# A change to a kernel

A Trainium2 kernel in raw Bass. Each change is traced through the code before it is run; then its result is given, and at the end why.

## The inputs

From the reference program:

~~~python
kernel_name = 'mk_gnn_resnorm_d4_gnn_r16_52db4a'
~~~

The reference program's inputs, by name, type and shape:

~~~text
x: float32 [6250, 64]
src: int32 [200000]
dst: int32 [200000]
edge_attr_32: float32 [200000, 32]
edge_weight: float32 [200000]
L0_gnn_W1: float32 [64, 256]
L0_gnn_al1: float32 [4, 64]
L0_gnn_ar1: float32 [4, 64]
L0_gnn_b1: float32 [4, 64]
L0_gnn_W2: float32 [64, 256]
L0_gnn_al2: float32 [4, 64]
L0_gnn_ar2: float32 [4, 64]
L0_gnn_b2: float32 [4, 64]
L1_gnn_W0: float32 [64, 64]
L1_gnn_b0: float32 [64]
L1_gnn_W1: float32 [64, 64]
L1_gnn_b1: float32 [64]
L1_gnn_W2: float32 [64, 64]
L1_gnn_b2: float32 [64]
L1_gnn_Wf: float32 [256, 64]
L1_gnn_bf: float32 [64]
L3_gnn_W1: float32 [64, 64]
L3_gnn_b1: float32 [64]
L3_gnn_We1: float32 [32, 64]
L3_gnn_be1: float32 [64]
L3_gnn_bias1: float32 [64]
L3_gnn_W2: float32 [64, 64]
L3_gnn_b2: float32 [64]
L3_gnn_We2: float32 [32, 64]
L3_gnn_be2: float32 [64]
L3_gnn_bias2: float32 [64]
L3_gnn_g1: float32 [64]
L3_gnn_beta1: float32 [64]
L3_gnn_g2: float32 [64]
L3_gnn_beta2: float32 [64]
~~~

## The kernel

This version passes the check below. Parts that the changes do not touch are left out, as marked.

~~~python
import math
import numpy as np
import concourse.bass as bass
from concourse import mybir
from contextlib import ExitStack
F32 = mybir.dt.float32
I32 = mybir.dt.int32
F16 = mybir.dt.float16
BF16 = mybir.dt.bfloat16
ALU = mybir.AluOpType
ACT = mybir.ActivationFunctionType
AX = mybir.AxisListType
N = 6250
# ... lines 14 to 21 left out
WG = 5
# ... lines 23 to 25 left out
NT = BN // 2
T = N // NT
B = N // BN
# ... lines 29 to 38 left out
EF = ED + 2
EC3 = CH * EF
AGG = F + 1
QC = 1 + 2 * F
# ... lines 43 to 45 left out
TH = T // 2
NSL = 3
UNIT = 6
LOW = 2048.0
# ... lines 50 to 58 left out
STEPS = 8
# ... lines 60 to 67 left out
def build(nc, a):
    ctx = ExitStack()
    with ctx:
# ... lines 71 to 80 left out
        adj_w_d = dram("adj_w_d", [NGR, P, 2, 2, TH, GN], F16)
# ... lines 82 to 114 left out
        seg_t = new(EF, N)
# ... lines 116 to 224 left out
        we = new(EF, QC)
# ... lines 226 to 231 left out
        colm = new(NT, 4, T)
        top[0] = max(top[0], fixed)
        hout = new(NT, T, F)
        per_node = new(NT, T, QC)
# ... lines 236 to 240 left out
        x_two = new(NT, T, F).bitcast(F16)
        sq = new(NT, T, F)
        x_one = new(NT, T, F).bitcast(F16)
        slot_off = [top[0] + i * (NG * T * GN // 2 + 6) for i in range(2)]
        top[0] += 2 * (NG * T * GN // 2 + 6)
        def weight_slot(off):
            return at(off, P, NG * T * GN // 2).bitcast(F16).rearrange("p (g l t n) -> p g l t n", g=NG, l=2, n=GN)
        def count_slot(off):
            return at(off, P, NG * T * GN // 2).bitcast(F16).rearrange("p (g t n) -> p g t n", g=NG, n=GN)
        w_slots = [weight_slot(o) for o in (slot_off[0], slot_off[1], seg_off)]
        c_slots = [count_slot(o) for o in (slot_off[0], slot_off[1], low_off)]
        extra = at(seg_off, 2 * F, N)
        assert top[0] <= SB, top[0]
        bank = [ctx.enter_context(nc.psum_tensor(f"bank{i}", [P, 512], F32)) for i in range(8)]
        def bc(ap, axis, n):
            v = ap.unsqueeze(axis)
            shape = list(v.shape)
            shape[axis] = n
            return v.to_broadcast(shape)
        S = {}
        def s(name):
            if name not in S:
                S[name] = sem(name)
            return S[name]
        for names in (
            "dve_step hi_evacuated prep_step consts_made pool_const  idx_here msg_ready edges_loaded heads_loaded weights_loaded x_loaded rec_stored "
            "ptr_rows_here ptr_back items_out items_back xT_loaded "
            "wgat_loaded el_psum table_made table_stored er_stored "
            "onehot_made keys_made pen_made rows_weighted adj_psum adj_evacuated ov_loaded ov_onehot ov_weighted ov_psum ov_added "
            "ov_stored logits_made exp_made win_psum ga_keys ga_pen win_evac "
# ... lines 271 to 277 stand in the diff
        rec_loaded = [sem(f"rec_loaded{i}") for i in range(NG)]
        rec_used = [sem(f"rec_used{i}") for i in range(NG)]
        gathered = [sem(f"gathered{i}") for i in range(RING)]
        msg_stored = [sem(f"msg_stored{i}") for i in range(RING)]
        rows_loaded = [sem(f"rows_loaded{i}") for i in range(NG)]
        er_loaded = {g: sem(f"er_loaded{g}") for g in (0, 2)}
        top_stored = [sem(f"top_stored{i}") for i in range(2)]
        adj_loaded = [sem(f"adj_loaded{i}") for i in range(NG)]
        adj_used = [sem(f"adj_used{i}") for i in range(NG)]
        adj_stored = [sem(f"adj_stored{i}") for i in range(3)]
        cv_loaded = [sem(f"cv_loaded{i}") for i in range(NSL)]
        cv_used = [sem(f"cv_used{i}") for i in range(NSL)]
        block = ctx.enter_context(nc.Block())
        def edge_rows(dram_ap, off):
            return dram_ap[bass.ds(off, CAP), :].rearrange("(p c) f -> p (c f)", c=CH)
        def nodes(dram_ap):
            return dram_ap.rearrange("(t p) f -> p t f", p=NT)
        def flat(ap):
            k = len(ap.shape) - 1
            if k == 1:
                return ap
            names = "abcde"[:k]
            return ap.rearrange(f"p {' '.join(names)} -> p ({' '.join(names)})")
        def wait_reg(eng, semaphore, value):
            eng.wait_ge(semaphore, value)
            eng.sem_inc(s(f"passed_{'sp' if eng is nc.sync else 'pool'}"), 1)
# ... lines 304 to 338 left out
        def halves(n):
            return (0, 1) if way(n) > 0 else (1, 0)
        def half(h):
            return slice(h * TH, (h + 1) * TH)
# ... lines 343 to 346 left out
        PREP = {name: i + 1 for i, name in enumerate(("wgat_cleared", "v_made", "ptr_rows_wanted", "ew_max", "ew_top", "idx_made", "ptr_made", "rec_made", "items_made", "pace_made"))}
# ... lines 348 to 383 left out
        def logit_weights_sync(sp):
            for l in range(2):
                sp.dma_start(wv[:, l, :], a[f"L0_gnn_W{l + 1}"]).then_inc(s("weights_loaded"), 16)
                for i, n in enumerate(("al", "ar")):
# ... lines 388 to 441 left out
        def windows_stored(sp, layer):
            sp.wait_ge(s("agg_stored"), 16 * B * (layer + 1))
# ... lines 444 to 446 left out
        ADJ = (tuple(range(0, NG, 2)), tuple(range(1, NG, 2)))
        ADJ_BASE = (0, B * len(ADJ[0]))
        def groups_before(layer, b, i):
            return b * len(ADJ[layer]) + (ADJ_BASE[layer] + i)
        def windows_before(layer, b, n):
            return b * (len(ADJ[layer]) * WG) + (ADJ_BASE[layer] * WG + n)
        def built_before(layer, g):
            return sum(1 for x in ADJ[layer] if x < g)
        def built_through(layer, g):
            return built_before(layer, g + 1) if g >= 0 else built_before(layer, g + 1 + NG) - len(ADJ[layer])
        def per_group(layer):
            return len(ADJ[layer]) * WG // NG
        def cycle(layer):
            return len(ADJ[layer]) * WG
        def steps_of(layer, g):
            return range(per_group(layer) * g, per_group(layer) * (g + 1))
        def owner(layer, n):
            return ADJ[layer][(n % cycle(layer)) // WG], n % WG
        def step_group(layer, x, w):
            return (built_before(layer, x) * WG + w) // per_group(layer)
        def keys_due(layer, g):
            return [x for x in range(NG) if g == (min(x, step_group(layer, x, 0)) if x in ADJ[layer] else x)]
        def keys_through(layer, g):
            order = [x for h in range(NG) for x in keys_due(layer, h)]
            return order.index(g) + 1
        def records_done(layer, g):
# ... lines 473 to 478 stand in the diff
            return seg_t[:, bass.ds(group * GN, GN)]
        def summed_with(layer, g):
# ... lines 481 to 486 stand in the diff
        gat_v = bank[4][0:NT, 0:4 * H]
        def none_before(b, n):
            return isinstance(b, int) and b == 0 and n < 0
        def former_group(g):
            return next(x for x in range(g - 1, g - NG - 1, -1) if (x % NG) % GS == g % GS)
        def wait_some(eng, semaphore, value):
            if not (isinstance(value, int) and value <= 0):
                eng.wait_ge(semaphore, value)
        def stage_stores(layer, b, slot):
            return b * 32 + 32 * sum(B for l in range(layer) if slot < len(ADJ[l]))
        LOADS = 16 * WG
        ROWS = 16 * WG
        ER_PART = {0: 2, 2: 3}
        AHEAD = 1
        def adj_window(d, group, node):
            return d[bass.ds(group, 1), :, :, bass.ds(node, WN)].rearrange("a p t n -> p (a t) n")
        def weight_window(group, node, i):
            return adj_w_d[bass.ds(group, 1), :, i // 2, i % 2, :, bass.ds(node, WN)].rearrange("a p t n -> p (a t) n")
        def item(eng, row, k, top_):
            return eng.value_load(items[0:1, bass.ds(k + row * NW, 1)], min_val=0, max_val=top_)
        def adj_overflow_sync(sp):
            count = sp.value_load(n_items, min_val=0, max_val=NW)
            with sp.If(count > 0):
                sp.wait_ge(s("ov_cleared"), 1)
                with sp.Fori(0, NGR) as group:
                    sp.dma_start(adj_k_d[bass.ds(group, 1), :, :, :].rearrange("a p t n -> p (a t n)"), zeros).then_inc(s("ov_zeroed"), 16)
# ... lines 513 to 570 left out
        def conv_weights_sync(sp):
            q = s("conv_w")
# ... lines 573 to 579 left out
            for i, n in enumerate(("L1_gnn_b0", "L1_gnn_b1", "L1_gnn_b2", "L1_gnn_bf", "L3_gnn_b1", "L3_gnn_b2", "L3_gnn_bias1", "L3_gnn_bias2",
                                   "L3_gnn_g1", "L3_gnn_beta1", "L3_gnn_g2", "L3_gnn_beta2")):
                sp.dma_start(bconv[:, i, :], a[n].unsqueeze(0).to_broadcast([P, F])).then_inc(q, 16)
            for i in range(2):
                sp.dma_start(we[0:ED, 1 + i * F:1 + (i + 1) * F], a[f"L3_gnn_We{i + 1}"]).then_inc(q, 16)
# ... lines 585 to 597 left out
        def conv_sync(sp, n):
            for i, u in batches(sp):
                b = block_of(n, i, u)
                for at_, half in enumerate(halves(n) if n < 3 else (0,)):
                    piece = u * (2 if n < 3 else 1) + at_
# ... lines 603 to 607 left out
                    if n < 3:
                        if n == 0 and slot == 2 and first(i):
                            sp.wait_ge(s("pn_psum"), B)
                        for g in range(NG):
                            sp.dma_start(flat(w_slots[slot][:, g]), adj_w_d[bass.ds(b * NG + g, 1), :, half, :, :, :].rearrange("g p l t n -> p (g l t n)")).then_inc(cv_loaded[slot], 16)
# ... lines 613 to 618 left out
        def _(sp):
# ... lines 620 to 634 left out
            for h in range(2):
                sp.wait_ge(s("cv_done"), 7 + h)
                sp.dma_start(nodes(a["out"])[:, half(h), :], x_sb[:, half(h), :]).then_inc(s("out_stored"), 16)
            sp.wait_ge(s("out_stored"), 32)
# ... lines 639 to 721 left out
        def prep_vector(d):
# ... lines 723 to 757 left out
            v.tensor_scalar(ews[:, 2:3], ews[:, 3:4], LOW / EWS, None, ALU.mult)
            d.drain()
            v.tensor_scalar(ews[:, 1:2], ews[:, 0:1], 1.0 / LOW, None, ALU.mult)
# ... lines 761 to 838 left out
        def pace_vector(d):
# ... lines 840 to 844 left out
            scale = float(STEPS) / WG
            behind = PER_BLOCK - STEPS * LEAD + HEAD
            v.tensor_scalar(pace_f[:, 1:2], pace_f[:, 0:1], scale, float(STEPS * NGR + behind), ALU.mult, ALU.add)
            d.drain()
            v.tensor_scalar(pace_f[:, 0:1], pace_f[:, 0:1], scale, float(behind), ALU.mult, ALU.add)
# ... lines 850 to 940 left out
        def weight_parts(d, parts, total):
            whole = total.rearrange("p (h t n) -> p h t n", h=2, n=WN)
            for h in range(2):
                v.tensor_scalar(parts[:, h, 0], whole[:, h], 1.0 / LOW, None, ALU.mult)
            d.drain()
            for h in range(2):
                v.scalar_tensor_tensor(parts[:, h, 1], parts[:, h, 0], -LOW, whole[:, h], ALU.mult, ALU.add)
        def win_vector(d, layer):
            ng = NG * B * layer
            def low_part(b, n):
# ... lines 951 to 956 left out
                for h in range(2):
                    last = v.scalar_tensor_tensor(parts[:, h, 1], parts[:, h, 0], -LOW, whole[:, h], ALU.mult, ALU.add)
# ... lines 959 to 1029 left out
        def adj_overflow_vector(d):
            d.wait_ge(s("win_evac"), NGR * 2)
            count = d.value_load(n_items, min_val=0, max_val=NW)
            with d.If(count > 0):
# ... lines 1034 to 1037 left out
                with d.Fori(0, count) as k:
# ... lines 1039 to 1045 left out
                    for h in range(2):
                        v.scalar_tensor_tensor(whole[:, h], ov_w[:, h, 0], LOW, ov_w[:, h, 1], ALU.mult, ALU.add)
# ... lines 1048 to 1061 left out
                    sg = seg_t[:, bass.ds(win * WN, WN)]
# ... lines 1063 to 1108 left out
            e = gat_v.rearrange("p (t k) -> p t k", k=2 * H)
            v.tensor_copy(xt_two[:, :, F + 1:XC], e[:, :, 0:H])
            v.tensor_copy(er_sb[:, bass.ds(b * 2, 2), :], e[:, :, H:2 * H])
        def redo_vector(d, layer):
            count = d.value_load(n_items, min_val=0, max_val=NW)
            with d.If(count > 0):
                if layer == 1:
                    d.drain().then_inc(s("redo_cleared"), 1)
                    d.wait_ge(s("redo_x"), 16)
                with d.Fori(0, B) as b:
                    k = b + layer * B
                    d.wait_ge(s("redo_den"), k + 1)
                    reciprocals(d)
                    d.drain().then_inc(s("redo_rec"), 1)
                    d.wait_ge(s("redo_psum"), k + 1)
                    normalise(d)
                    d.drain().then_inc(s("redo_y"), 1)
                    if layer == 0:
                        d.wait_ge(s("redo_tanh"), k + 1)
                    heads_sum(d)
                    if layer == 1:
                        add_heads(d, b)
                        d.drain().then_inc(s("redo_made"), 1)
                    else:
                        d.drain().then_inc(s("redo_h"), 1)
                        mean(d)
# ... lines 1135 to 1144 stand in the diff
            rows = x_sb[:, t, :]
            v.tensor_reduce(colm[:, 0, t], rows, AX.X, ALU.add)
            d.drain()
            v.tensor_scalar(colm[:, 0, t], colm[:, 0, t], 1.0 / F, None, ALU.mult)
            d.drain()
            v.tensor_tensor(rows, rows, bc(colm[:, 0, t], 2, F), ALU.subtract)
            d.drain()
            v.tensor_tensor(sq[:, t, :], rows, rows, ALU.mult)
            d.drain()
            v.tensor_reduce(colm[:, 1, t], sq[:, t, :], AX.X, ALU.add)
            d.drain()
            v.tensor_scalar(colm[:, 1, t], colm[:, 1, t], 1.0 / F, LN_EPS, ALU.mult, ALU.add)
            d.drain().then_inc(s("ln_var"), 1)
            d.wait_ge(s("ln_std"), ln_count[0])
            v.reciprocal(colm[:, 3, t], colm[:, 2, t])
            d.drain()
            v.tensor_tensor(rows, rows, bc(colm[:, 3, t], 2, F), ALU.mult)
            d.drain()
        def per_node_weights_vector(d):
            d.wait_ge(s("conv_w"), CONV_W)
            v.memset(we[0:ED, 0:1], 0.0)
            v.memset(we[ED:EF, :], 0.0)
            d.drain()
            v.tensor_copy(we[ED:EF, 0:1], ident[ED:EF, EF - 1:EF])
            v.tensor_tensor(we[ED:ED + 1, 1:QC], bsum[ED:ED + 1, 0, :], bsum[ED:ED + 1, 1, :], ALU.add)
            d.drain().then_inc(s("we_made"), 1)
            for i in range(2):
                v.scalar_tensor_tensor(aggs[:, i * F:(i + 1) * F], bconv[:, 8 + i, :], -1.0, bconv[:, 8 + i, :], ALU.mult, ALU.max)
            d.drain()
            for i in range(2):
                v.tensor_reduce(xmax[:, i:i + 1], aggs[:, i * F:(i + 1) * F], AX.X, ALU.max)
            d.drain()
            v.scalar_tensor_tensor(xmax[:, 2:3], xmax[:, 0:1], float(math.ceil(math.sqrt(N))), xmax[:, 1:2], ALU.mult, ALU.add)
            d.drain()
            v.tensor_scalar(xmax[:, 2:3], xmax[:, 2:3], 1e-30, None, ALU.max)
            d.drain()
            power_of_two(d, xmax[:, 3:4], xmax[:, 2:3])
            over_power(scl[:, 5, 0:1], xmax[:, 3:4], XTOP)
# ... lines 1183 to 1192 stand in the diff
            d.drain().then_inc(s("ln_var"), 1)
            ln_count[0] += 1
            d.wait_ge(s("ln_std"), ln_count[0])
            v.reciprocal(colm[:, 3, :], colm[:, 2, :])
            d.drain()
            v.tensor_tensor(dinv, colm[:, 3, :], colm[:, 0, :], ALU.mult)
            d.drain()
        def top_scale(d, n):
            if n == 0:
                v.tensor_reduce(xmax[0:NT, 0:1], dinv, AX.X, ALU.max)
                d.drain()
                v.tensor_scalar(xmax[0:NT, 0:1], xmax[0:NT, 0:1], math.sqrt(F), None, ALU.mult)
            else:
                v.tensor_reduce(xmax[0:NT, 0:1], colm[:, 0, 0:B], AX.X, ALU.max)
            d.drain().then_inc(s("top_x"), 1)
            k = n + 2
            d.wait_ge(s("top_xt"), k)
            v.tensor_reduce(xmax[0:1, 1:2], bank[6][0:1, 0:NT], AX.X, ALU.max)
            d.drain()
            v.tensor_scalar(xmax[0:1, 1:2], xmax[0:1, 1:2], 1e-30, None, ALU.max)
            d.drain().then_inc(s("top_x"), 1)
            d.wait_ge(s("top_xb"), k)
            v.tensor_copy(xmax[:, 2:3], bank[6][:, 256:257])
            d.drain()
            power_of_two(d, xmax[:, 3:4], xmax[:, 2:3])
            over_power(scl[:, n, 0:1], xmax[:, 3:4], XTOP)
            v.tensor_scalar(scl[:, n, 1:2], xmax[:, 3:4], 2.0 ** -XTOP, ews[:, 2:3], ALU.mult, ALU.mult)
            d.drain()
        def parts_half(d, n, x_in, t):
            up = scl[0:NT, n, 0:1]
            v.tensor_scalar(x_one[:, t, 0:F], x_in[:, t, :], up, None, ALU.mult)
            d.drain()
            v.scalar_tensor_tensor(x_one[:, t, F:2 * F], x_in[:, t, :], up, x_one[:, t, 0:F], ALU.mult, ALU.subtract)
            d.drain().then_inc(s("x_hl"), 1)
        def parts_vector(d, n, x_in):
            top_scale(d, n)
            for h in halves(n):
                parts_half(d, n, x_in, half(h))
        def ones_of(n):
            return x_alt if n == 3 else x_one
        LN_BLOCKS = 3
        def layer_norm_block(d, b, n, into):
# ... lines 1235 to 1237 left out
            v.tensor_reduce(colm[:, 0, t2], rows, AX.X, ALU.add)
            d.drain()
            v.tensor_scalar(colm[:, 0, t2], colm[:, 0, t2], 1.0 / F, None, ALU.mult)
            d.drain()
            v.tensor_tensor(rows, rows, bc(colm[:, 0, t2], 2, F), ALU.subtract)
# ... lines 1243 to 1245 left out
            v.tensor_reduce(colm[:, 1, t2], yc, AX.X, ALU.add)
            d.drain()
            v.tensor_scalar(colm[:, 1, t2], colm[:, 1, t2], 1.0 / F, LN_EPS, ALU.mult, ALU.add)
            d.drain().then_inc(s("ln_var"), 1)
            d.wait_ge(s("ln_std"), b + (count + 1))
            v.reciprocal(colm[:, 3, t2], colm[:, 2, t2])
            d.drain()
            v.tensor_tensor(rows, rows, bc(colm[:, 3, t2], 2, F), ALU.mult)
# ... lines 1254 to 1266 left out
        def conv_vector(d, n, x_in, x_out):
# ... lines 1268 to 1282 left out
            def post(b, par, k, foremost=False):
# ... lines 1284 to 1291 left out
                if n < 3:
# ... lines 1293 to 1299 left out
                    if n < 2:
                        v.tensor_tensor(x_out[:, t2, :], yc, dv, ALU.mult)
                        d.drain()
                        v.tensor_reduce(colm[:, 0, bass.ds(b, 1)], x_out[:, t2, :].rearrange("p t f -> p (t f)"), AX.X, ALU.max)
# ... lines 1304 to 1307 left out
                else:
                    l = n - 4
                    v.tensor_tensor(yc, y, per_node[:, t2, 1 + l * F:1 + (l + 1) * F], ALU.add)
# ... lines 1311 to 1344 left out
            if n in (2, 3):
                d.drain().then_inc(s("x_hl"), 1)
# ... lines 1347 to 1350 left out
            if n in (2, 3):
                d.drain().then_inc(s("x_hl"), 1)
# ... lines 1353 to 1376 left out
            v.tensor_tensor(stat[:, 4, :], stat[:, 4, :], bconv[0:NT, 8 + 2 * l, :], ALU.mult)
            d.drain()
            v.tensor_tensor(stat[:, 1, :], stat[:, 1, :], stat[:, 4, :], ALU.mult)
            d.drain()
            v.tensor_tensor(stat[:, 1, :], bconv[0:NT, 9 + 2 * l, :], stat[:, 1, :], ALU.subtract)
            d.drain()
        def batch_norm_half(d, z, t):
            v.tensor_tensor(z[:, t, :], z[:, t, :], bc(stat[:, 4, :], 1, TH), ALU.mult)
            d.drain()
            v.tensor_tensor(z[:, t, :], z[:, t, :], bc(stat[:, 1, :], 1, TH), ALU.add)
            d.drain()
        @block.vector
        def _(d):
            logit_weights_vector(d)
            ptr_vector(d)
            prep_vector(d)
            d.sem_inc(s("dve_step"), HEAD)
            items_vector(d)
            pace_vector(d)
            d.wait_ge(s("items_back"), 32)
            win_vector(d, 0)
            win_overflow_vector(d, 0)
            redo_vector(d, 0)
            d.drain().then_inc(s("table_made"), 1)
            win_vector(d, 1)
            adj_overflow_vector(d)
# ... lines 1403 to 1414 stand in the diff
            v.tensor_scalar(own_w[:, 0:NT], ident[0:NT, 0:NT], ews[0:NT, 1:2], None, ALU.mult)
            v.tensor_copy(own_c[:, 0:NT], ident[0:NT, 0:NT])
            v.tensor_copy(wcc[0:F, 0, :], ident[0:F, 0:F])
            v.tensor_copy(wcc[F:2 * F, 0, :], ident[F:2 * F, F:2 * F])
            for n in (3, 4):
                v.memset(scl[:, n, 0:1], 4096.0)
                v.memset(scl[:, n, 1:2], 1.0 / 4096.0)
            d.drain().then_inc(s("cv_done"), 1)
            conv_vector(d, 0, xin, hout)
            parts_vector(d, 1, hout)
            d.drain().then_inc(s("cv_done"), 1)
            conv_vector(d, 1, hout, xin)
            parts_vector(d, 2, xin)
            d.drain().then_inc(s("cv_done"), 1)
            conv_vector(d, 2, xin, None)
            d.sem_inc(s("low_free"), 1)
            v.memset(extra, 0.0)
            d.drain().then_inc(s("cv_done"), 1)
            extra_vector(d, 3)
            conv_vector(d, 3, None, x_sb)
            ln_count[0] += 2 * B
            clear_sums(d)
            d.drain().then_inc(s("cv_done"), 1)
            extra_vector(d, 4)
            conv_vector(d, 4, None, hout)
            batch_norm_factors(d, 0)
            for h in halves(5):
                batch_norm_half(d, hout, half(h))
                parts_half(d, 5, hout, half(h))
# ... lines 1444 to 1449 left out
            for h in range(2):
                t = half(h)
# ... lines 1452 to 1456 left out
        mm = nc.tensor.matmul
        def prep_tensor(pe):
# ... lines 1459 to 1461 left out
            for t in range(T):
                last = mm(bank[7][0:NT, t * 2 * H:(t + 1) * 2 * H], lhsT=xT_sb[:, t * NT:(t + 1) * NT], rhs=vw[:, 0, :], start=True, stop=True)
            last.then_inc(s("el_psum"), 1)
            pe.wait_ge(s("prep_step"), PREP["ew_max"])
            mm(bank[6][0:1, 0:P], lhsT=ews[:, 3:4], rhs=ident, start=True, stop=True).then_inc(s("top_xt"), 1)
            pe.wait_ge(s("prep_step"), PREP["ew_top"])
            mm(bank[6][:, 256:257], lhsT=ones[0:1, :], rhs=ews[0:1, 2:3], start=True, stop=True).then_inc(s("top_xb"), 1)
        def seg_mms(out, ef_slot, w, oh):
            for c in range(CH):
                last = mm(out, lhsT=ef_sl[:, ef_slot, w, c * EF:(c + 1) * EF], rhs=oh[:, c, :], start=(c == 0), stop=(c == CH - 1))
            return last
        def adj_window_mms(slot, wb, cb):
            for c in range(CH):
                for i in range(2):
                    mm(wb, lhsT=row_oh[:, slot, c, i, :], rhs=col_oh[:, slot, c, :], start=(c == 0 and i == 0), stop=(c == CH - 1 and i == 1))
            for c in range(CH):
                last = mm(cb, lhsT=row_oh[:, slot, c, 2, :], rhs=col_oh[:, slot, c, :], start=(c == 0), stop=(c == CH - 1))
            return last
        def top_mms(nw):
            for i in range(-(-nw // TW)):
                k = min(TW, nw - i * TW) * WH
                last = mm(bank[5][0:k, i * P:(i + 1) * P], lhsT=top_e[:, i * TW * WH:i * TW * WH + k], rhs=ident, start=True, stop=True)
            return last
        def diag_mms(nw):
            for i in range(-(-nw // TW)):
                k = min(TW, nw - i * TW) * WH
                last = mm(bank[5][:, 2 * P + i * TW * WH:2 * P + i * TW * WH + k], lhsT=ones[0:k, :], rhs=diag[0:k, i, 0:k], start=True, stop=True)
            return last
        def agg_mms(out, g, w):
            for c in range(CH):
                last = mm(out, lhsT=rows_sl[:, g, w, c, 0:AGG], rhs=grh[:, g, w * CH + c, :], start=(c == 0), stop=(c == CH - 1))
# ... lines 1493 to 1565 left out
        def head_slices():
            for half in range(2):
                for h in range(H):
                    yield half * H + h, h, gst[:, h, half * NT:(half + 1) * NT]
        def den_mms():
            for k, h, part_ in head_slices():
                last = mm(gat_den[:, k:k + 1], lhsT=part_, rhs=wgat[:, h, F:AGG], start=True, stop=True)
            return last
        def gat_mms():
            for k, h, part_ in head_slices():
                last = mm(gat_sum[:, k * F:(k + 1) * F], lhsT=part_, rhs=wgat[:, h, 0:F], start=True, stop=True)
            return last
        def transpose_mm():
            return mm(gat_tr, lhsT=hm.rearrange("p i f -> p (i f)"), rhs=ident[0:NT, 0:NT], start=True, stop=True)
        def logit_mm():
            return mm(gat_v, lhsT=hT, rhs=vw_two, start=True, stop=True)
        def redo_tensor(pe, layer):
            count = pe.value_load(n_items, min_val=0, max_val=NW)
            with pe.If(count > 0):
                with pe.Fori(0, B) as b:
                    k = b + layer * B
                    pe.wait_ge(s("redo_loaded"), k * 16 + 16)
                    den_mms().then_inc(s("redo_den"), 1)
                    pe.wait_ge(s("redo_rec"), k + 1)
                    gat_mms().then_inc(s("redo_psum"), 1)
                    if layer == 0:
                        pe.wait_ge(s("redo_h"), k + 1)
                        transpose_mm().then_inc(s("redo_hT"), 1)
                        pe.wait_ge(s("redo_hTc"), k + 1)
# ... lines 1595 to 1603 stand in the diff
        def by_group(out):
            return out.rearrange("p (g n) -> p g n", n=GN)
        def weighted_mms(out, n, slot, half, t):
            first_, tile = half == halves(n)[0] and t == 0, half * TH + t
            mm(by_group(out), lhsT=x_one[:, tile, :], rhs=w_slots[slot][0:NT, :, 0, t, :], start=first_, stop=False)
            return mm(by_group(out), lhsT=x_two[:, tile, :], rhs=w_slots[slot][0:NT, :, 1, t, :], start=False, stop=False)
        def count_mms(out, n, slot, t, stop=False):
            return mm(by_group(out), lhsT=ones_of(n)[:, t, :], rhs=c_slots[slot][0:NT, :, t, :], start=t == 0, stop=stop)
        def top_scale_tensor(pe, n):
            if n >= 3:
                return
            k = n
            pe.wait_ge(s("top_x"), 2 * k + 1)
            mm(bank[6][0:1, 0:NT], lhsT=xmax[0:NT, 0:1], rhs=ident[0:NT, 0:NT], start=True, stop=True).then_inc(s("top_xt"), 1)
            pe.wait_ge(s("top_x"), 2 * k + 2)
            mm(bank[6][:, 256:257], lhsT=ones[0:1, :], rhs=xmax[0:1, 1:2], start=True, stop=True).then_inc(s("top_xb"), 1)
        def extra_tensor(pe, n):
            count = pe.value_load(n_items, min_val=0, max_val=NW)
            with pe.If(count > 0):
                pe.wait_ge(s("cv_done"), n + 1)
                with pe.Fori(0, B) as b:
                    k = b + (n - 3) * B
                    pe.wait_ge(s("ex_loaded"), k * 16 + 16)
                    pe.wait_ge(s("ex_done"), k)
                    for t in range(T):
                        last = count_mms(bank[6][:, 0:BN], n, 0, t, t == T - 1)
                    last.then_inc(s("ex_psum"), 1)
                pe.wait_ge(s("ex_done"), (n - 2) * B)
                if kept(n):
                    pe.wait_ge(s("ex_again"), 16 * (n - 3))
        def conv_tensor(pe, n):
            two = n == 0
            def product(k):
                pe.wait_ge(s("cv_aggc"), k + 1)
                pe.wait_ge(s("cv_ev"), k)
                for half in range(2):
                    last = mm(bank[2][0:NT, half * F:(half + 1) * F], lhsT=aggs[:, half * NT:(half + 1) * NT],
                              rhs=wconv[:, n, :] if n < 3 else wcc[:, n - 3, :], start=True, stop=True)
                last.then_inc(s("cv_y"), 1)
            def transposes(par, k):
                pe.wait_ge(s("cv_ev"), k + 1)
                for i in range(2 if two else 1):
                    for half in range(2):
                        last = mm(bank[3 + i][0:F, half * NT:(half + 1) * NT], lhsT=xd[:, par, half, :] if i else yc[:, half, :], rhs=ident[0:NT, 0:NT], start=True, stop=True)
                last.then_inc(s("cv_yT"), 1)
            def final(k):
                pe.wait_ge(s("cv_yTc"), k + 1)
                for half in range(2):
                    for i in range(2 if two else 1):
                        last = mm(bank[5][0:NT, half * F:(half + 1) * F], lhsT=yT[:, i, half * NT:(half + 1) * NT], rhs=wf[:, 0 if i else n + 1, :],
                                  start=(i == 0), stop=(not two or i == 1))
                last.then_inc(s("cv_f"), 1)
            def own_rows(par, k):
                pe.wait_ge(s("cv_self"), k + 1)
                for half in range(2):
                    last = mm(bank[par][:, half * NT:(half + 1) * NT], lhsT=xd_hl[:, par, half, :], rhs=(own_w if n < 3 else own_c)[:, 0:NT], start=False, stop=half == 1)
                last.then_inc(s("cv_psum"), 1)
            for i, u in batches(pe):
# ... lines 1662 to 1666 left out
                if n < 3:
                    for at_, half in enumerate(halves(n)):
                        slot, uses, loads = slot_uses(n, i, 2 * u + at_)
                        if start:
                            pe.wait_ge(s("x_hl"), 2 * n + at_ + 1)
                            pe.wait_ge(s("x_low"), 2 * n + at_ + 1)
                        pe.wait_ge(cv_loaded[slot], loads * (16 * NG))
                        for t in range(TH):
                            last = weighted_mms(out, n, slot, half, t)
                            if start:
                                continue
                            if at_ == 0 and t == TH // 2:
                                product(k - 1)
                            if at_ == 1 and t == 0:
                                transposes(1 - par, k - 1)
                            if at_ == 1 and t == TH // 2:
                                final(k - 1)
                        last.then_inc(cv_used[slot], 1)
                else:
                    slot, uses, loads = slot_uses(n, i, u)
                    pe.wait_ge(cv_loaded[slot], loads * (16 * NG))
                    for t in range(T):
                        if start and t in (0, TH):
                            pe.wait_ge(s("x_hl"), 2 * n + (1 if t == 0 else 2))
                        last = count_mms(out, n, slot, t)
                        if t == TH and not start:
                            product(k - 1)
                    last.then_inc(cv_used[slot], 1)
                own_rows(par, k)
            k = n * B + B - 1
            product(k)
            if n < 3:
                transposes(0, k)
                final(k)
        def batch_norm_tensor(pe, l):
            for i in range(2):
                pe.wait_ge(s("bn_sum"), 2 * l + i + 1)
                mm(bank[6][0:NT, 0:F], lhsT=ones[0:NT, 0:NT], rhs=stat[:, 0, :], start=True, stop=True).then_inc(s("bn_mean"), 1)
        @block.tensor
        def _(pe):
            prep_tensor(pe)
            pe.wait_ge(s("table_made"), 1)
            for layer in range(2):
                win_tensor(pe, layer)
                if layer == 1:
                    adj_overflow_tensor(pe)
                win_overflow_tensor(pe, layer)
# ... lines 1714 to 1720 stand in the diff
                if n >= 4:
                    batch_norm_tensor(pe, n - 4)
        act_ = nc.scalar.activation
        def weigh_rows(slot, rec):
            for c in range(CH):
                for i in range(2):
                    last = act_(row_oh[:, slot, c, i, :], row_oh[:, slot, c, 2, :], ACT.Copy, scale=rec[:, c * REC + 2 + i:c * REC + 3 + i])
            return last
        def penalties(oh, out):
            return act_(flat(out), flat(oh), ACT.Copy, scale=BIG, bias=-BIG)
        def win_scalar(act, layer):
            ng = NG * B * layer
            def weigh(b, n):
                g, w = owner(layer, n)
                act.wait_ge(s("onehot_made"), windows_before(layer, b, n + 1))
                weigh_rows(n % OHS, rec_sl[:, g, w, :]).then_inc(s("rows_weighted"), 1)
            def evacuate(b, n):
                if none_before(b, n):
                    return
                g, w = owner(layer, n)
                slot = built_before(layer, g)
                wb, cb = pair(n % cycle(layer))
                if w == 0:
                    act.wait_ge(adj_stored[slot], stage_stores(layer, b, slot))
                act.wait_ge(s("adj_psum"), windows_before(layer, b, n + 1))
                act_(stage_c[:, slot, :, w * WN:(w + 1) * WN], cb[:, 0:T * WN].rearrange("p (t n) -> p t n", n=WN), ACT.Copy).then_inc(s("cnt_evacuated"), 1)
                act_(stage_w[:, slot, :, 0, :, w * WN:(w + 1) * WN], wb[:, 0:T * WN].rearrange("p (h t n) -> p h t n", h=2, n=WN), ACT.Copy, scale=1.0 / LOW).then_inc(s("hi_evacuated"), 1)
# ... lines 1748 to 1757 left out
            def finish(b, g):
                group = b * NG + g
                act.wait_ge(s("win_psum"), group + (ng + 1))
                if g == 0:
                    wait_some(act, s("agg_stored"), b * 16 + 16 * B * layer)
                    wait_some(act, s("gat_psum"), b + layer * B)
                for x in summed_with(layer, g):
                    act_(group_sums(b * NG + x), seg_sum, ACT.Copy)
                act_(gst[:, :, g * GN:(g + 1) * GN], agg_sum.rearrange("p (n h) -> p h n", h=H), ACT.Identity, bias=tiny).then_inc(s("win_evac"), 1)
                if g == NG - 1:
                    act.wait_ge(s("win_evac"), group + (ng + 1))
                    act.dma_start(agg_d[:, :, bass.ds(b * BN, BN)], gst).then_inc(s("agg_stored"), 16)
            def dense(b, g):
                if g == 2:
                    act.wait_ge(s("gat_y"), b + 1)
                    act_(flat(yv), flat(yv), ACT.Tanh).then_inc(s("gat_tanh"), 1)
                if g == 4:
                    act.wait_ge(s("gat_hT"), b + 1)
                    wait_some(act, s("gat_v"), b)
                    act_(hT, gat_tr, ACT.Copy, scale=1.0 / H).then_inc(s("gat_hTc"), 1)
# ... lines 1778 to 1787 left out
            for b in rounds(act, B):
                for g in range(NG):
# ... lines 1790 to 1802 left out
                    act_(flat(grh[:, g]), flat(gd[:, g % GS]), ACT.Exp).then_inc(s("exp_made"), 1)
# ... lines 1804 to 1823 left out
                    act.wait_ge(s("ov_onehot"), k + 1)
                    weigh_rows(0, rec_sl[:, 0, 0, :]).then_inc(s("ov_weighted"), 1)
        def win_overflow_scalar(act, layer):
            count = act.value_load(n_items, min_val=0, max_val=NW)
            with act.If(count > 0):
                with act.Fori(0, count) as k:
                    kk = ga_base(act, layer) + k
                    act.wait_ge(s("ga_keys"), kk + 1)
                    penalties(coh[:, 0, 0:CH, :], pen[:, 0:CH, :]).then_inc(s("ga_pen"), 1)
                    act.wait_ge(s("ga_logits"), kk + 1)
                    act_(top_o[:, 2, :], top_o[:, 2, :], ACT.Exp)
                    act_(grh[:, 0, 0:CH, :], gd[:, 0, 0:CH, :], ACT.Exp).then_inc(s("ga_exp"), 1)
        def redo_scalar(act, layer):
            if layer == 1:
                return
            count = act.value_load(n_items, min_val=0, max_val=NW)
            with act.If(count > 0):
                with act.Fori(0, B) as b:
                    act.wait_ge(s("redo_y"), b + 1)
                    act_(flat(yv), flat(yv), ACT.Tanh).then_inc(s("redo_tanh"), 1)
                    act.wait_ge(s("redo_hT"), b + 1)
                    act_(hT, gat_tr, ACT.Copy, scale=1.0 / H).then_inc(s("redo_hTc"), 1)
        std_count = [0]
        def std_scalar(act, t):
            std_count[0] += 1
            act.wait_ge(s("ln_var"), std_count[0])
# ... lines 1850 to 1858 stand in the diff
            act_(colm[:, 2, t2], colm[:, 1, t2], ACT.Sqrt).then_inc(s("ln_std"), 1)
        def identity_conv_scalar(act, n):
            for i, u in batches(act):
# ... lines 1862 to 1878 stand in the diff
                for i in range(2 if n == 0 else 1):
                    last = act_(yT[:, i, :], bank[3 + i][0:F, 0:BN], ACT.Copy)
                last.then_inc(s("cv_yTc"), 1)
            for i, u in batches(act):
                k = i * UNIT + u + n * B
                if not (first(i) and u == 0):
                    sums(1 - u % 2, k - 1)
                    transposed(k - 1)
                    if n == 2:
                        std_block(act, i * UNIT + u - 1, n)
            sums(0, n * B + B - 1)
            transposed(n * B + B - 1)
            if n == 2:
                std_block(act, B - 1, n)
        @block.scalar
        def _(act):
            act.wait_ge(s("el_psum"), 1)
            for layer in range(2):
                act.wait_ge(s("table_made"), layer + 1)
                if layer == 0:
                    act.dma_start(table_rows(0), xt).then_inc(s("table_stored"), 16)
                act.dma_start(nodes(er_d), er_sb).then_inc(s("er_stored"), 16)
                win_scalar(act, layer)
                if layer == 1:
                    adj_overflow_scalar(act)
# ... lines 1904 to 1911 stand in the diff
                if n == 3:
                    identity_conv_scalar(act, n)
                    std_count[0] += 2 * B
                if n >= 4:
                    act.wait_ge(s("bn_var"), n - 3)
                    act_(stat[:, 3, :], stat[:, 2, :], ACT.Sqrt).then_inc(s("bn_std"), 1)
            for h in range(2):
                std_scalar(act, half(h))
_OUT = ((N, F), "float32")
def kernel(**inputs):
    import concourse.bacc as bacc
    from concourse.bass_utils import run_bass_kernel_spmd as run
    nc = bacc.Bacc("TRN2", target_bir_lowering=False, num_devices=1)
    g = {k: np.ascontiguousarray(v) for k, v in inputs.items()}
    pad = EP - E
    src = np.concatenate([g.pop("src"), np.zeros(pad, np.int32)])
    dst = np.concatenate([g.pop("dst"), np.full(pad, N + 22, np.int32)])
    ew = g.pop("edge_weight")
    ea = g.pop("edge_attr_32")
    feats = np.zeros((EP, EF), np.float32)
    feats[:E, 0:ED] = ea
    feats[:E, ED] = 1.0
    feats[:E, ED + 1] = ew
    def blocks(v):
        return np.ascontiguousarray(v.reshape(NBLK, P, BK).transpose(1, 0, 2)).reshape(P, EC)
    g["src"] = blocks(src)
# ... lines 1938 to 1951 left out
~~~

## The check

Each version is built for the chip and then run in the instruction-level simulator with its race detector on. The run must end, and the outputs must be finite and agree with the reference within bounds. A version can fail by a data race, a semaphore race, a deadlock, NaN or inf, wrong values, a read of memory that it has not written, or a refusal by the build. The simulator fills memory that was never written with NaN and refuses most reads of bytes that still belong to an earlier tile.

## Change 1, to the kernel above

~~~diff
--- before.py
+++ after.py
@@ -271,7 +271,7 @@
             "ga_loaded ga_top ga_topt ga_diag ga_topp ga_logits ga_exp ga_psum ga_added "
             "ga_stored agg_stored vw_two_made gat_den gat_rec gat_psum gat_y gat_tanh gat_h gat_hT gat_hTc gat_v gat_xt "
             "redo_cleared redo_x redo_loaded redo_den redo_rec redo_psum redo_y redo_tanh redo_h redo_hT redo_hTc redo_v redo_made redo_stored "
-            "conv_w we_made pn_psum pn_evac pn_evac_act out_stored ln_var ln_std passed_sp passed_pool "
+            "conv_w we_made deg_psum pn_psum pn_evac out_stored ln_var ln_std passed_sp passed_pool "
             "ov_cleared ov_zeroed ex_loaded ex_again ex_psum ex_done cnt_evacuated low_free top_x top_xt top_xb x_hl x_low cv_self cv_psum cv_aggc cv_y cv_ev cv_yT cv_yTc cv_f cv_done bn_sum bn_mean bn_var bn_std "
         ).split():
             s(names)
@@ -473,6 +473,9 @@
             return [x for x in range(NG) if g == (max(x, step_group(layer, x, WG - 1)) if x in ADJ[layer] else x)]
         def pair(n):
             return ((bank[0], bank[1]), (bank[2], bank[3]), (bank[5], bank[7]))[n % 3]
+        STD_AFTER = 5
+        TOP_AFTER = 12
+        LOW_AFTER = 20
         def pn_sum(b):
             return bank[b % 4][0:NT, 0:2 * QC].rearrange("p (t q) -> p t q", q=QC)
         def group_sums(group):
@@ -481,6 +484,7 @@
             return [x for x in ADJ[layer] if step_group(layer, x, WG - 1) == g]
         agg_sum = bank[6][0:AGG, 0:WG * WH]
         seg_sum = bank[6][0:EF, WG * WH:WG * WH + GN]
+        degrees = bank[4][0:NT, 0:T]
         gat_den = bank[4][0:NT, 0:2 * H]
         gat_sum = bank[4][0:NT, 0:2 * H * F]
         gat_tr = bank[4][0:2 * F, 0:NT]
@@ -1135,10 +1139,6 @@
                         d.wait_ge(s("redo_v"), k + 1)
                         logit_parts(d, b)
                         d.drain().then_inc(s("redo_made"), 1)
-        def per_node_vector(d):
-            for b in range(0, B, 2):
-                d.wait_ge(s("pn_psum"), b + 1)
-                v.tensor_copy(per_node[:, 2 * b:2 * b + 2, :], pn_sum(b)).then_inc(s("pn_evac"), 1)
         ln_count = [0]
         def layer_norm(d, t):
             ln_count[0] += 1
@@ -1183,10 +1183,8 @@
             v.tensor_scalar(scl[:, 5, 1:2], xmax[:, 3:4], 2.0 ** -XTOP, None, ALU.mult)
             d.drain()
         def degrees_vector(d):
-            d.drain()
-            d.wait_ge(s("agg_stored"), 16 * B * 2)
-            d.wait_ge(s("pn_evac_act"), B // 2)
-            v.tensor_scalar(colm[:, 3, :], per_node[:, :, 0], 1.0, None, ALU.add)
+            d.wait_ge(s("deg_psum"), 1)
+            v.tensor_scalar(colm[:, 3, :], degrees, 1.0, None, ALU.add)
             d.drain()
             v.tensor_scalar(colm[:, 0, :], colm[:, 3, :], 0.0, None, ALU.is_gt)
             v.tensor_scalar(colm[:, 1, :], colm[:, 3, :], 1e-30, None, ALU.max)
@@ -1403,12 +1401,13 @@
             win_overflow_vector(d, 1)
             redo_vector(d, 1)
             per_node_weights_vector(d)
-            per_node_vector(d)
-            degrees_vector(d)
-            top_scale(d, 0)
+            d.wait_ge(s("agg_stored"), 16 * B * 2)
             for h in halves(0):
                 t = half(h)
                 layer_norm(d, t)
+                if h == halves(0)[0]:
+                    degrees_vector(d)
+                    top_scale(d, 0)
                 v.tensor_tensor(xin[:, t, :], x_sb[:, t, :], bc(dinv[:, t], 2, F), ALU.mult)
                 d.drain()
                 parts_half(d, 0, xin, t)
@@ -1595,9 +1594,14 @@
                         logit_mm().then_inc(s("redo_v"), 1)
         def per_node_tensor(pe):
             pe.wait_ge(s("we_made"), 1)
+            for t in range(T):
+                last = mm(degrees[:, t:t + 1], lhsT=seg_t[:, t * NT:(t + 1) * NT], rhs=we[:, 0:1], start=True, stop=True)
+            last.then_inc(s("deg_psum"), 1)
             for b in range(B):
+                if b == TOP_AFTER:
+                    top_scale_tensor(pe, 0)
                 if b >= 4:
-                    pe.wait_ge(s("pn_evac_act" if b % 2 else "pn_evac"), (b - 4) // 2 + 1)
+                    pe.wait_ge(s("pn_evac"), b - 3)
                 for half in range(2):
                     last = mm(pn_sum(b)[:, half, :], lhsT=seg_t[:, (2 * b + half) * NT:(2 * b + half + 1) * NT], rhs=we, start=True, stop=True)
                 last.then_inc(s("pn_psum"), 1)
@@ -1714,7 +1718,8 @@
                 redo_tensor(pe, layer)
             per_node_tensor(pe)
             for n in range(6):
-                top_scale_tensor(pe, n)
+                if n:
+                    top_scale_tensor(pe, n)
                 if n >= 3:
                     extra_tensor(pe, n)
                 conv_tensor(pe, n)
@@ -1850,9 +1855,14 @@
             act_(colm[:, 2, t], colm[:, 1, t], ACT.Sqrt).then_inc(s("ln_std"), 1)
         def per_node_scalar(act):
             act.wait_ge(s("agg_stored"), 16 * B * 2)
-            for b in range(1, B, 2):
+            for b in range(B):
+                if b == STD_AFTER:
+                    std_scalar(act, half(halves(0)[0]))
+                    std_scalar(act, slice(0, T))
+                if b == LOW_AFTER:
+                    low_features(act, 0, 0)
                 act.wait_ge(s("pn_psum"), b + 1)
-                act_(per_node[:, 2 * b:2 * b + 2, :], pn_sum(b), ACT.Copy).then_inc(s("pn_evac_act"), 1)
+                act_(per_node[:, 2 * b:2 * b + 2, :], pn_sum(b), ACT.Copy).then_inc(s("pn_evac"), 1)
         def std_block(act, b, n):
             t2 = bass.ds(b * 2, 2)
             act.wait_ge(s("ln_var"), b + (LN_BLOCKS + (n - 2) * B + 1))
@@ -1862,17 +1872,20 @@
                 if not (first(i) and u == 0):
                     std_block(act, i * UNIT + u - 1, n)
             std_block(act, B - 1, n)
+        def low_features(act, n, at_):
+            act.wait_ge(s("x_hl"), 2 * n + at_ + 1)
+            t = half(halves(n)[at_])
+            act_(x_two[:, t, :], x_one[:, t, :], ACT.Copy, scale=1.0 / LOW).then_inc(s("x_low"), 1)
         def conv_scalar(act, n):
             def sums(par, k):
                 act.wait_ge(s("cv_psum"), k + 1)
                 act.wait_ge(s("cv_y"), k)
                 act_(aggs, bank[par][:, 0:BN], ACT.Copy, scale=scl[:, n, 1:2]).then_inc(s("cv_aggc"), 1)
-            for at_, h in enumerate(halves(n)):
-                act.wait_ge(s("x_hl"), 2 * n + at_ + 1)
-                t = slice(h * TH, (h + 1) * TH)
-                act_(x_two[:, t, :], x_one[:, t, :], ACT.Copy, scale=1.0 / LOW).then_inc(s("x_low"), 1)
+            for at_ in range(2):
                 if n == 0 and at_ == 0:
                     std_scalar(act, half(halves(0)[1]))
+                else:
+                    low_features(act, n, at_)
             def transposed(k):
                 act.wait_ge(s("cv_yT"), k + 1)
                 act.wait_ge(s("cv_f"), k)
@@ -1904,8 +1917,6 @@
                 win_overflow_scalar(act, layer)
                 redo_scalar(act, layer)
             per_node_scalar(act)
-            std_scalar(act, slice(0, T))
-            std_scalar(act, half(halves(0)[0]))
             for n in range(6):
                 if n < 3:
                     conv_scalar(act, n)
~~~

### Trace

1. The hunks, in order:
   - Names: `pn_evac_act` goes, `deg_psum` comes.
   - Constants `STD_AFTER = 5`, `TOP_AFTER = 12`, `LOW_AFTER = 20`.
   - `degrees = bank[4][0:NT, 0:T]`.
   - `per_node_vector` is removed with its `pn_psum` waits.
   - `degrees_vector` waits on `deg_psum` and reads `degrees`.
   - Vector main: waits `agg_stored`, then runs the first layer-norm half, degrees, `top_scale(d, 0)`, then the rest.
   - PE: T degree matmuls into bank 4; `top_scale_tensor(pe, 0)` at b = 12; `pn_evac` wait of `b - 3`.
   - PE main: `top_scale_tensor` skipped for n = 0.
   - ACT: evacuates every b, with two std steps at b = 5 and `low_features(act, 0, 0)` at b = 20.
   - `conv_scalar` head reshaped; the two std calls leave the ACT main.

2. Sizes. Line 22's neighbours are left out, but `N = 6250` with `T = N // NT`, `B = N // BN` and NT at most 128 fits NT = 125, T = 50, BN = 250, B = 25. The closing `sums(0, n * B + B - 1)` needs the last block to have u = 0: 24 mod UNIT 6 is 0, which agrees. The numbers below use B = 25.

3. Is `degrees` the right value? `we[ED:EF, 0:1]` is the last column of an identity, so column 0 of `we` selects the edge-weight sum. Matmul t takes `seg_t[:, t * NT:(t + 1) * NT]`, the same columns that `per_node[:, t, 0]` used as t = 2b + half. It fills 50 fp32 columns of one bank, [125, 1] each. Every matmul has `start=True` and nothing accumulates; the Trainium skill says `first_mm` clears bits, not data, so earlier columns survive. Values agree.

4. Who else holds bank 4? Its earlier users are `gat_den`, `gat_sum`, `gat_tr`, `gat_v`. PE writes after `we_made`, which the vector raises behind a drain after `win_vector(d, 1)` and `redo_vector(d, 1)`, so vector reads are done. ACT reads `gat_tr` only for copies that signal `gat_hTc` or `redo_hTc`, consumed by PE before its logit matmul. Later, bank 4 is written by conv 0 `transposes` behind `cv_ev`, a vector signal after degrees. The vector waits `deg_psum` 1, incremented on the last matmul. This access is ordered.

5. Do `ln_var` and `ln_std` still pair? Vector: half h0 raises `ln_var` to 1 and waits `ln_std` 1; degrees raises 2, waits 2; half h1 raises 3. ACT: at b = 5 the calls count 1 on half h0 and 2 on `slice(0, T)`, then in `conv_scalar` n = 0, at_ = 0, count 3 on half h1. The slices match their rows. `colm` is reused by degrees only after the first half has drained, and `dinv` is made before the second half overwrites `colm`. LN_BLOCKS = 3 agrees.

6. Can the interleaving lock up? ACT at b = 5 needs `ln_var` 1 (vector, behind `agg_stored`) and `ln_var` 2 (behind `deg_psum`, before PE's loop). Meanwhile PE reaches at most b = 8, stopped by `pn_evac` 6 when five are done; ACT resumes. At b = 12 PE needs `top_x` 1 and 2; the first follows `dinv`, available after ACT's b = 5 steps. The second needs `top_xt` 2, which prep made 1 and this matmul makes 2. At b = 20 ACT needs `x_hl` 1, which follows `top_xb` 2 from PE at b = 12. No cycle. Bank 6 is free by then: the vector has waited `agg_stored` 16 * B * 2 before raising `top_x`.

7. Pn ring. Block b goes to `bank[b % 4]`, and PE waits `pn_evac` b - 3: at b = 4 one evacuation, at b = 12 nine, at b = 24 twenty-one (blocks 0 to 20). Each is the evacuation of block b - 4. Inside the loop this is exact. After it, the evacuations of blocks 21 to 24, in banks 1, 2, 3, 0, have no wait on PE in `per_node_tensor`.

8. What holds PE at the start of conv 0? Printed: `pe.wait_ge(s("x_hl"), 2 * n + at_ + 1)`, `pe.wait_ge(s("x_low"), 2 * n + at_ + 1)`, then `cv_loaded[slot]`. For at_ = 0 those are 1 and 1. Before the change, `x_low` 1 came from ACT in `conv_scalar`, after all of `per_node_scalar`, and the vector's even evacuations preceded `x_hl`. So the old waits covered all four banks.

9. Now `x_low` 1 is raised by `low_features(act, 0, 0)` at b = 20, before ACT evacuates block 20. PE issues block 24 only after `pn_evac` 21, meaning block 20 is out; at that moment `x_hl` and `x_low` are both already at least 1. So after the block 24 matmuls into bank 0, neither wait stops PE.

10. Which bank does conv 0 write first? The lines defining `out` and `par` are left out, but `sums` reads `bank[par][:, 0:BN]`, `own_rows` writes `bank[par]`, calls in ACT use `1 - u % 2` for the former block, and the tail uses 0 for u = 0. So the first block uses par = 0: bank 0. `weighted_mms(out, 0, slot, half, 0)` with `start=True` writes 250 columns of bank 0, all 128 partitions (x_one has 2F rows). ACT's `act_(per_node[:, 48:50, :], pn_sum(24), ACT.Copy)` reads bank 0, partitions 0 to 124, only after `pn_psum` 25, PE's last act before conv 0.

11. Could another wait order them? `cv_loaded[slot]` comes from SP; the only `pn_psum` wait in `conv_sync` is for `slot == 2`, and `pn_psum` B signals the matmul, not the evacuation. The `x_low` 2 wait does follow all evacuations, since ACT raises it in `conv_scalar`, but PE meets it only at at_ = 1, after TH matmuls of the first half. `product`, `transposes` and `final` are skipped under `start`. Five lines before the `if n < 3` are unseen; no printed line orders the pair. The Trainium skill's PSUM page says that a TensorE write and a ScalarE read of one bank and quadrant at once is a collision, and colliding reads return wrong data.

12. Banks 1 to 3 (blocks 21 to 23) are next written by conv after the `x_low` 2 wait, so they are covered. `per_node` reads by the vector come in conv 4 and 5, far behind ACT signals such as `cv_aggc`.

13. Forecast: counts and waits close without deadlock and the values match. The remaining fault is the early `x_low` 1, which leaves conv 0's first matmuls in bank 0 unordered with ACT's evacuation of block 24. The race detector should report it; only an unseen wait in the five lines would avert it.

Verdict before the run: it fails with a data race (chance of passing: 13 in 100).

### Result

The version failed with a data race.

~~~text
PsumBankConflict: PSUM bank conflict (core 0): Activation READ(bank0) and the earlier PE WRITE(bank0) both use PSUM bank 0, partitions 0-31, and nothing orders them: the earlier instruction is PE instruction #12255 and engine Activation is only synchronized with PE instructions through #12254.
Prior Instruction I-15261 :  PE Matmult wait:S[cv_loaded0]>=80 out=[dt.float32@bank0_set:[[512, 128], [1, 250]]] in=[dt.float16@arena_set+80064:[[106000, 125], [2500, 5], [1, 50]], dt.float16@arena_set+73664:[[106000, 125], [1, 128]]] start_tensor_calc=True stop_tensor_calc=False tile_size=(128, 128) tile_position=(0, 0) 
Current Instruction I-24245 : ACT Activation wait:S[pn_psum]>=25 out=[dt.float32@arena_set+23768:[[53000, 125], [1, 258]]] in=[dt.float32@bank0_set:[[512, 125], [1, 258]], 0, 1, 0] func=ActivationFunctionType.Copy  update:S[pn_evac]++1
~~~

## Trying a fix

Steps 9 to 11 found this: the PE Matmult into bank0 waits only for `cv_loaded0`, while Activation's `pn_psum` 25 copy still reads bank0. `x_low` 1 now precedes that copy. PE needs all B `pn_evac` increments before conv 0, and the end of `per_node_tensor` supplies that point.

~~~diff
--- before.py
+++ after.py
@@ -1606,4 +1606,5 @@
                     last = mm(pn_sum(b)[:, half, :], lhsT=seg_t[:, (2 * b + half) * NT:(2 * b + half + 1) * NT], rhs=we, start=True, stop=True)
                 last.then_inc(s("pn_psum"), 1)
+            pe.wait_ge(s("pn_evac"), B)
         def by_group(out):
             return out.rearrange("p (g n) -> p g n", n=GN)
~~~

ACT raises `pn_evac` once for each of the B blocks, so the new wait puts every copy before conv 0's first matmul. It cannot lock up: after block 24 ACT needs only `pn_psum` 25 and `x_hl` 1, both of which follow from work PE has already issued. The early `low_features` and the interleaving stay. The remaining risk is a second fault in conv 0 or in a left-out memory overlap that the stop at block 24 concealed. Chance of passing: 90 in 100.

The patched version passed the check.

The run confirms that the `pn_evac` wait of B cures the fault; the patched version was not run on a chip. It gives up only conv 0's overlap with the last copies, and the early `low_features` stays. A wait just before conv 0's first matmul would serve too. The sentence before the patch that the PE Matmult "waits only for `cv_loaded0`" gives the wait on that instruction alone: PE also waits for `x_hl` 1 and `x_low` 1 ahead of it, and neither covers the copy. The forecast's "ACT needs only `pn_psum` 25 and `x_hl` 1" is off: PE's `pn_evac` 21 before block 24 already implies that ACT passed `x_hl` 1.

## Why change 1 failed

The rule is the one in the message: a PE write and an Activation read of one PSUM bank, on the same partitions, need an order between them. Before the change two waits gave it: the vector evacuated the even blocks before it raised `x_hl`, and ACT raised `x_low` only after its own evacuations.

On a chip the result could be wrong too (not run): the matmul can replace block 24's sums before they are read.

The trace in hindsight. The forecast was right. Steps 7 to 10 decided it, and what the verdict takes from them holds: 21 evacuations suffice for block 24, `x_low` 1 is raised before block 20's, and bank 0 takes both block 24 and conv 0's first sum. Two details are false. Step 11 counts TH matmuls in the first half; `weighted_mms` issues two per tile, so there are 2 * TH. Step 10's "2F rows" of `x_one` are the 2F columns of one tile, which give the output its 128 partitions. Step 2 inferred NT, B and BN without the left-out lines, and the message agrees with all three. Steps 10 and 11 rested on left-out lines for `par`, `out` and a possible wait; the bank and the missing order that the message reports settle both. Step 11's claim about `conv_sync` covered its printed lines alone. The ordering of bank 4 in step 4 and the absence of a lock-up in step 6 are supported by the patched version's pass, in the simulator only.

To carry over. When a signal is raised earlier inside a loop that evacuates a ring of PSUM banks, check which later writers relied on that signal to cover the last trips, because the in-loop wait leaves the last ring's worth of blocks uncovered.
